# A change to a kernel

A Trainium2 kernel in raw Bass for eight cores. Each change is traced through the code before it is run; then its result is given, and at the end why.

## The inputs

From the reference program:

~~~python
kernel_name = 'mk_seq_postln_d1_jaxref_1024_c28d5e'
def setup_inputs(seed: int = 0):
    np.random.seed(seed)
    _w = jnp.asarray
    def _L0_attn_setup():
        import jax, jax.numpy as jnp
        import numpy as np
        DIM = 1024
        B, S = (4, 4096)
        key = jax.random.key(seed)
        ks = jax.random.split(key, 8)
        scale = 1.0 / np.sqrt(DIM)
        x = jax.random.normal(ks[0], (B, S, DIM), dtype=jnp.float32)
        Wk = jax.random.normal(ks[1], (DIM, DIM), dtype=jnp.float32) * scale
        Wv = jax.random.normal(ks[2], (DIM, DIM), dtype=jnp.float32) * scale
        Wr = jax.random.normal(ks[3], (DIM, DIM), dtype=jnp.float32) * scale
        Wo = jax.random.normal(ks[4], (DIM, DIM), dtype=jnp.float32) * scale
        time_decay = jax.random.normal(ks[5], (DIM,), dtype=jnp.float32) * 0.01 - 5.0
        time_first = jax.random.normal(ks[6], (DIM,), dtype=jnp.float32) * 0.01
        return {'x': x, 'Wk': Wk, 'Wv': Wv, 'Wr': Wr, 'Wo': Wo, 'time_decay': time_decay, 'time_first': time_first}
    _L0_attn_in = _L0_attn_setup()
    def _L0_ffn_setup():
        import jax, jax.numpy as jnp
        import numpy as np
        IN_F = 1024
        OUT_F = 1024
        N_EXPERTS = 8
        TOP_K = 2
        key = jax.random.key(seed)
        ks = jax.random.split(key, 5)
        scale_in = 1.0 / np.sqrt(IN_F)
        x = jax.random.normal(ks[0], (4, 2048, IN_F), dtype=jnp.float32)
        W_experts = jax.random.uniform(ks[1], (N_EXPERTS, OUT_F, IN_F), jnp.float32, -scale_in, scale_in)
        b_experts = jax.random.uniform(ks[2], (N_EXPERTS, OUT_F), jnp.float32, -scale_in, scale_in)
        W_router = jax.random.uniform(ks[3], (N_EXPERTS, IN_F), jnp.float32, -scale_in, scale_in)
        b_router = jax.random.uniform(ks[4], (N_EXPERTS,), jnp.float32, -scale_in, scale_in)
        return {'x': x, 'W_experts': W_experts, 'b_experts': b_experts, 'W_router': W_router, 'b_router': b_router}
    _L0_ffn_in = _L0_ffn_setup()
    _d = {
        "L0_attn_x": _L0_attn_in["x"],
        "L0_attn_Wk": _L0_attn_in["Wk"],
        "L0_attn_Wv": _L0_attn_in["Wv"],
        "L0_attn_Wr": _L0_attn_in["Wr"],
        "L0_attn_Wo": _L0_attn_in["Wo"],
        "L0_attn_time_decay": _L0_attn_in["time_decay"],
        "L0_attn_time_first": _L0_attn_in["time_first"],
        "L0_ffn_W_experts": _L0_ffn_in["W_experts"],
        "L0_ffn_b_experts": _L0_ffn_in["b_experts"],
        "L0_ffn_W_router": _L0_ffn_in["W_router"],
        "L0_ffn_b_router": _L0_ffn_in["b_router"],
    }
    _x0 = _d["L0_attn_x"]
    _d["L0_attn_x"] = jax.random.normal(jax.random.fold_in(jax.random.key(seed), 1), (8, 2048, 1024), dtype=_x0.dtype)
    del _x0
    return _d
~~~

## The kernel

This version passes the check below. Parts that the changes do not touch are left out, as marked.

~~~python
import numpy as np
import concourse.bass as bass
import concourse.mybir as mybir
from concourse.bass_utils import run_bass_kernel_spmd
from contextlib import ExitStack
F32 = mybir.dt.float32
BF16 = mybir.dt.bfloat16
I32 = mybir.dt.int32
AF = mybir.ActivationFunctionType
ALU = mybir.AluOpType
AX = mybir.AxisListType
T = 2048
D = 1024
DC = 8
NE = 8
NCH = 4
TT = 16
GT = (8, 4, 4)
G0 = (0, 8, 12)
EARLY = 9
NT = 39
REACH = (23, 31, NT)
TD = 11
TL = 4
PT = (29, 31, 33, 35, 37)
EPS = 1e-5
W0 = 16512
SEQ = [(c, ec) for c in (0, 1) for ec in range(DC)] + [(2, ec) for ec in range(5)]
# ... lines 29 to 31 left out
POS = {unit: u for u, unit in enumerate(SEQ)}
def build_nc():
    nc = bass.Bass("TRN2", target_bir_lowering=False)
    xh = nc.dram_tensor("xh", [NCH, 4, 128, 1024], F32, kind="ExternalInput").ap()
    xt = nc.dram_tensor("xt", [T, D], F32, kind="ExternalInput").ap()
    wp = nc.dram_tensor("wp", [DC, 3, 128, 1024], F32, kind="ExternalInput").ap()
    wo = nc.dram_tensor("wo", [D, D], F32, kind="ExternalInput").ap()
    we = nc.dram_tensor("we", [NE, D, D], F32, kind="ExternalInput").ap()
    wrt = nc.dram_tensor("wrt", [128, DC * NE], F32, kind="ExternalInput").ap()
    brt = nc.dram_tensor("brt", [128, NE], F32, kind="ExternalInput").ap()
    bex = nc.dram_tensor("bex", [NE, D], F32, kind="ExternalInput").ap()
    td = nc.dram_tensor("td", [128, DC], F32, kind="ExternalInput").ap()
    tf = nc.dram_tensor("tf", [128, DC], F32, kind="ExternalInput").ap()
    out = nc.dram_tensor("out", [T, D], F32, kind="ExternalOutput").ap()
    xs_d = nc.dram_tensor("xs_d", [NT * 128, D], BF16).ap()
    ys_d = nc.dram_tensor("ys_d", [NT * 128, D], BF16).ap()
    with ExitStack() as outer:
        def osb(name, shape, dt=F32, st=outer):
            return st.enter_context(nc.sbuf_tensor(name, shape, dt))
        def sem(name):
            return outer.enter_context(nc.semaphore(name))
# ... lines 53 to 55 left out
        W = [osb(f"W{dc}", [128, NE * 1024], BF16) for dc in range(DC)]
# ... lines 57 to 62 left out
        brt_sb = osb("brt_sb", [128, NE])
# ... lines 64 to 69 left out
        eidx = osb("eidx", [128, NE])
        kthr = osb("kthr", [128, 32])
        jidx = osb("jidx", [128, NT])
        seg = [osb(f"seg{n}", [128, 8 * n], BF16) for n in (8, 4)]
        seg.append(seg[1])
        bns = osb("bns", [128, 24])
        mv1, mv2 = osb("mv1", [128, 2 * TT]), osb("mv2", [128, 2 * TT])
        rs1 = osb("rs1", [128, TT])
# ... lines 78 to 83 left out
        lg = [osb(f"lg{g}", [128, 8 * GT[g]]) for g in range(3)]
        oh = [osb(f"oh{g}", [128, 16 * GT[g]]) for g in range(3)]
        rca, rcb = osb("rca", [128, 64]), osb("rcb", [128, 64])
        rcc = osb("rcc", [128, 128])
        rcd = osb("rcd", [128, 32])
        selb = osb("selb", [128, 64], BF16)
        incb = osb("incb", [128, 64], BF16)
        mx1, mx2 = osb("mx1", [128, TT]), osb("mx2", [128, TT])
# ... lines 92 to 99 left out
        slot = osb("slot", [128, 2 * TT], I32)
        gate = osb("gate", [128, 2 * TT])
        den = osb("den", [128, TT])
        gd = [osb(f"gd{g}", [128, 8 * GT[g]], BF16) for g in range(3)]
        with ExitStack() as ph0:
            iota_c = osb("iota_c", [128, 128], I32, ph0)
            cmpA = osb("cmpA", [128, 32 * 8], BF16, ph0)
# ... lines 107 to 114 left out
        ph1.close()
        xsT = [osb(f"xsT{i}", [128, 1024], BF16) for i in range(4)]
        yb = [osb(f"yb{i}", [128, 1024], BF16) for i in range(2)]
        g1b = [osb(f"g1b{i}", [128, 1024], BF16) for i in range(2)]
        g2b = [osb(f"g2b{i}", [128, 1024], BF16) for i in range(2)]
        rows = [osb(f"rows{i}", [128, 1024], BF16) for i in range(2)]
        bexb = osb("bexb", [NE, D], BF16)
        gT = osb("gT", [NE, 1024], BF16)
        with ExitStack() as ph2:
            cmpB = osb("cmpB", [128, 30 * 32], BF16, ph2)
        z = [osb(f"z{i}", [128, 1024]) for i in range(3)]
        psR = outer.enter_context(nc.psum_tensor("psR", [128, 512], F32))
        psY = outer.enter_context(nc.psum_tensor("psY", [128, 1024], F32))
        with ExitStack() as q1:
            psT = q1.enter_context(nc.psum_tensor("psT", [128, 1024], BF16))
        psB = outer.enter_context(nc.psum_tensor("psB", [128, 512], F32))
        with ExitStack() as q2:
            psP = [q2.enter_context(nc.psum_tensor(f"psP{i}", [128, 512], F32)) for i in range(4)]
        pr = [outer.enter_context(nc.psum_tensor(f"pr{i}", [128, 1024], F32)) for i in range(2)]
        ring = [psY] + pr
# ... lines 135 to 142 left out
        d_sc = [sem(f"d_sc{g}") for g in range(3)]
        d_xs = [sem(f"d_xs{i}") for i in range(4)]
        d_ys = [sem(f"d_ys{i}") for i in range(2)]
        d_g1 = [sem(f"d_g1_{i}") for i in range(2)]
        d_g2 = [sem(f"d_g2_{i}") for i in range(2)]
        d_rows = [sem(f"d_rows{i}") for i in range(2)]
        pe_xt, xt_ev = sem("pe_xt"), sem("xt_ev")
        d_gt = [sem(f"d_gt{i}") for i in range(TL)]
# ... lines 151 to 157 left out
        dve_step, act_step = sem("dve_step"), sem("act_step")
        pe_y, y_done, ln_done, x1_done = sem("pe_y"), sem("y_done"), sem("ln_done"), sem("x1_done")
        pe_tp, x1T_ev, pe_rt = sem("pe_tp"), sem("x1T_ev"), sem("pe_rt")
        sel_done, pe_rank, slot_done, te_done = sem("sel_done"), sem("pe_rank"), sem("slot_done"), sem("te_done")
        dl_done, ex_done, gate_done = sem("dl_done"), sem("ex_done"), sem("gate_done")
        pe_fm, yb_ev = sem("pe_fm"), sem("yb_ev")
        pe_gt, gT_ev, pe_bia, bia_done = sem("pe_gt"), sem("gT_ev"), sem("pe_bia"), sem("bia_done")
        dg_done, pe_sum = sem("dg_done"), sem("pe_sum")
        z1_done, z_done, ln2_done, o_done = sem("z1_done"), sem("z_done"), sem("ln2_done"), sem("o_done")
        def xcol(c, dc):
            o = 7 * 1024 + dc % 2 * 512
            return W[c % 2 * 4 + dc // 2][:, o:o + 512]
        def turned(j):
            return len([i for i in range(j % 4, j + 1, 4) if i not in PT])
        def fbuf(j):
            return pr[j % 2] if j < 8 else ring[(j - 8) % 3]
        def wcol(ec, kind, dc):
            n = ec * 3 + kind
            o = (4 + n // 8) * 1024 + dc * 128
            return W[n % 8][:, o:o + 128]
# ... lines 178 to 182 left out
        def _(g):
# ... lines 184 to 255 left out
            for grp in (1, 2):
                g.wait_ge(slot_done, grp + 1)
                g.wait_ge(x1_done, G0[grp] + GT[grp])
                scatter(range(G0[grp], G0[grp] + GT[grp]), d_sc[grp])
                if grp == 1:
                    g.wait_ge(pe_rt, TT)
                    g.dma_start(out=bexb[:], in_=bex[:, :]).then_inc(d_bex, 16)
            def gather(t, k, dst, s):
                rows = REACH[(t >= 8) + (t >= 12)] * 128
                g.indirect_dma_start(
                    out=dst[:], out_offset=None, in_=ys_d[0:rows, :],
                    in_offset=bass.IndirectOffsetOnAxis(ap=slot[:, k * TT + t:k * TT + t + 1], axis=0)
                ).then_inc(s, 16)
            def stored(grp):
                for i in range(2):
                    g.wait_ge(d_ys[i], 16 * len(range(i, REACH[grp], 2)))
            stored(0)
            for t in range(TD + 1):
                if t == G0[1]:
                    stored(1)
                if t >= 2:
                    g.wait_ge(z_done, t - 1)
                gather(t, 0, g1b[t % 2], d_g1[t % 2])
                gather(t, 1, g2b[t % 2], d_g2[t % 2])
            stored(2)
            for t in range(TT - TL, TT):
                gather(t, 0, gt[t - TT + TL][0], d_gt[t - TT + TL])
                gather(t, 1, gt[t - TT + TL][1], d_gt[t - TT + TL])
        @block.tensor
        def _(t):
            te_reg = t.alloc_register("te_reg")
            def unit(u):
                c, ec = SEQ[u]
                for kind in range(3):
                    done = (pe_v, pe_k, pe_r)[kind]
                    n = 3 * u + kind
                    if c == 0:
                        t.wait_ge(d_w[ec * 3 + kind], 16)
                    if c and ec == 0 and kind == 0:
                        t.wait_ge(d_x[c], 64)
                    if n >= 4:
                        t.wait_ge((v_ev, kv_done, th_ev)[(n - 4) % 3], (n - 4) // 3 + 1)
                    for dc in range(DC):
                        if n == 0 and dc % 2 == 0:
                            t.wait_ge(d_x0[dc // 2], 16)
                        ins = t.matmul(psP[n % 4][:, :], wcol(ec, kind, dc), xcol(c, dc),
                                       start=(dc == 0), stop=(dc == DC - 1))
                    ins.then_inc(done, 1)
            def omm(i):
                c = i // 4
                ps = psY if i < 12 else ring[(i - 12) % 3]
                if i == 0:
                    t.wait_ge(d_wo, 16)
                if i == 13:
                    t.wait_ge(v_ev, 32)
                    t.wait_ge(kv_done, 32)
                    t.wait_ge(th_ev, 32)
                if 1 <= i <= 12:
                    t.wait_ge(y_done, i)
                if i == 15:
                    t.wait_ge(y_done, 13)
                for dc in range(DC):
                    t.wait_ge(attn_done, POS[c, dc] + 1)
                    for h in range(2):
                        ins = t.matmul(ps[:, h * 512:(h + 1) * 512],
                                       X1[:, i * 1024 + dc * 128:i * 1024 + (dc + 1) * 128],
                                       wob[:, dc * 1024 + h * 512:dc * 1024 + (h + 1) * 512],
                                       start=(dc == 0), stop=(dc == DC - 1))
                ins.then_inc(pe_y, 1)
            def otr(i):
                t.wait_ge(x1_done, i + 1)
                if i == 0:
                    t.wait_ge(consts_done, 1)
                else:
                    t.wait_ge(x1T_ev, i)
                for dc in range(DC):
                    ins = t.transpose(psT[:, dc * 128:(dc + 1) * 128],
                                      X1[:, i * 1024 + dc * 128:i * 1024 + (dc + 1) * 128], ident[:])
                ins.then_inc(pe_tp, 1)
            def ort(i):
                t.wait_ge(x1T_ev, i + 1)
                if i == 0:
                    t.wait_ge(d_wrt, 16)
                if i == 8:
                    t.wait_ge(slot_done, 1)
                if i == 12:
                    t.wait_ge(sel_done, 2)
                for dc in range(DC):
                    ins = t.matmul(psR[:, i * 8:(i + 1) * 8], x1T[:, dc * 128:(dc + 1) * 128],
                                   wrt_sb[:, dc * 8:(dc + 1) * 8], start=(dc == 0), stop=(dc == DC - 1))
                ins.then_inc(pe_rt, 1)
            def rank(grp):
                nt = GT[grp]
                n, o = nt * 8, 128
                t.wait_ge(sel_done, grp + 1)
                if grp:
                    t.wait_ge(slot_done, grp)
                ps = psY if grp else psR
                if grp == 1:
                    t.wait_ge(y_done, TT)
                t.matmul(ps[:, o:o + n], low_q[:], selb[:, 0:n], start=True, stop=False)
                t.matmul(ps[:, o:o + n], sum_q[:], incb[:, 0:n], start=False, stop=True)
                t.matmul(ps[:, 256:264], sum_q[:], bass.AP(incb, nt - 1, [[64, 128], [nt, 8]]),
                         start=True, stop=True).then_inc(pe_rank, 1)
            def fmm(j):
# ... lines 361 to 368 left out
                if j in PT:
                    t.wait_ge(xt_ev, PT.index(j) + 1)
                else:
                    t.wait_ge(d_xs[j % 4], 16 * turned(j))
                if j < 2:
                    t.wait_ge(y_done, 14 + j)
                elif j < 8:
                    t.wait_ge(yb_ev, j - 1)
                elif j == 8:
# ... lines 378 to 397 left out
            def xtr(m):
# ... lines 399 to 403 left out
                for dc in range(DC):
                    ins = t.transpose(psT[:, dc * 128:(dc + 1) * 128], rows[m % 2][:, dc * 128:(dc + 1) * 128],
                                      ident[:])
                ins.then_inc(pe_xt, 1)
            def gtr(b):
                t.wait_ge(gate_done, (1, 3)[b])
                if b == 0:
                    t.wait_ge(x1T_ev, TT)
                else:
                    t.wait_ge(bia_done, 8)
                for k in range(8):
                    i = b * 8 + k
                    grp = (i >= 8) + (i >= 12)
                    nt = GT[grp]
                    src = bass.AP(gd[grp], i - G0[grp], [[8 * nt, 128], [nt, 8]])
                    ins = t.transpose(psT[0:8, k * 128:(k + 1) * 128], src, ident[:])
                ins.then_inc(pe_gt, 1)
            def bias(i):
                t.wait_ge(gT_ev, i // 8 + 1)
                if i == 0:
                    t.wait_ge(d_bex, 16)
                    t.wait_ge(slot_done, 3)
                else:
                    t.wait_ge(bia_done, i)
                for h, ps in ((0, psB), (1, psR)):
                    ins = t.matmul(ps[:, :], gT[:, i % 8 * 128:(i % 8 + 1) * 128], bexb[:, h * 512:(h + 1) * 512],
                                   start=True, stop=True)
                ins.then_inc(pe_bia, 1)
            def total(i):
                n = i - TD
                t.wait_ge(bia_done, TT)
                if n < 3:
                    t.wait_ge(yb_ev, NT - 2 + n)
                else:
                    t.wait_ge(o_done, i - 2)
                for h in range(2):
                    hs = slice(h * 512, (h + 1) * 512)
                    t.matmul(fbuf(NT + n)[:, hs], ident[:], X1[:, i * 1024 + h * 512:i * 1024 + (h + 1) * 512],
                             start=True, stop=False)
            def add(i):
                n = i - TD
                t.wait_ge(dg_done, n + 1)
                if i == TD:
                    t.wait_ge(d_g1[i % 2], 16 * (i // 2 + 1))
                    t.wait_ge(d_g2[i % 2], 16 * (i // 2 + 1))
                    got = (g1b[i % 2], g2b[i % 2])
                else:
                    t.wait_ge(d_gt[i - TT + TL], 32)
                    got = gt[i - TT + TL]
                for k in range(2):
                    for h in range(2):
                        hs = slice(h * 512, (h + 1) * 512)
                        ins = t.matmul(fbuf(NT + n)[:, hs], dcol_of(i, k), got[k][:, hs], start=False, stop=(k == 1))
                ins.then_inc(pe_sum, 1)
            for u in range(24):
                unit(u)
                if u >= 8 and u % 2:
                    i = u // 2 - 4
                    if i >= 2:
                        ort(i - 2)
                    if i:
                        otr(i - 1)
                    omm(i)
            unit(24)
            ort(6)
            otr(7)
# ... lines 470 to 473 left out
            omm(8)
            unit(28)
            rank(0)
            omm(9)
            unit(29)
            otr(8)
            omm(10)
            unit(30)
            ort(8)
            otr(9)
            omm(11)
            unit(31)
            ort(9)
            otr(10)
            omm(12)
            ort(10)
            otr(11)
            omm(13)
            ort(11)
            otr(12)
            omm(14)
            omm(15)
            ort(12)
            otr(13)
            for j in range(NT):
                fmm(j)
                if j == 0:
                    rank(1)
                if j == 3:
                    rank(2)
                if j == 5:
                    gtr(0)
                if 10 <= j < 18:
                    bias(j - 10)
                if j == 18:
                    gtr(1)
                if 19 <= j < 27:
                    bias(j - 11)
                if j + 2 in PT:
                    xtr(PT.index(j + 2))
            for i in range(TD, TD + 3):
                total(i)
            add(TD)
            for k in range(36):
                t.matmul(psB[:, :], ident[:], X1[:, TD * 1024:TD * 1024 + 512], start=True, stop=True)
            for i in range(TD + 1, TD + 3):
                add(i)
            for i in range(TD + 3, TT):
                total(i)
                add(i)
        @block.vector
        def _(v):
            nstep = 0
            def step(ins):
                nonlocal nstep
                nstep += 1
                ins.then_inc(dve_step, 1)
                v.wait_ge(dve_step, nstep)
            def ts(o, i, s1, op0, s2=None, op1=None):
                if op1 is None:
                    return v.tensor_scalar(out=o, in0=i, scalar1=s1, scalar2=None, op0=op0)
                return v.tensor_scalar(out=o, in0=i, scalar1=s1, scalar2=s2, op0=op0, op1=op1)
            def tt(o, a, b, op):
                return v.tensor_tensor(out=o, in0=a, in1=b, op=op)
            def unit(u):
                c, ec = SEQ[u]
                b = u % 2
                v.wait_ge(v_ev, u + 1)
                v.wait_ge(pe_k, u + 1)
                if u:
                    v.wait_ge(attn_done, u)
                tt(kv[:], psP[(3 * u + 1) % 4][:, :], vb[b][:], ALU.mult).then_inc(kv_done, 1)
                if c == 0:
                    v.memset(st[:, 0:1], 0.0)
                else:
                    v.tensor_copy(out=st[:, 0:1], in_=carry[:, ec:ec + 1])
                v.wait_ge(kv_done, u + 1)
                step(v.tensor_tensor_scan(out=st[:, 1:513], data0=bass.AP(dcol, ec, [[DC, 128], [0, 512]]),
                                          data1=kv[:], initial=0.0 if c == 0 else carry[:, ec:ec + 1],
                                          op0=ALU.mult, op1=ALU.add))
                if c < NCH - 1:
                    v.tensor_copy(out=carry[:, ec:ec + 1], in_=st[:, 512:513])
                step(v.scalar_tensor_tensor(out=kv[:], in0=kv[:], scalar=eucol[:, ec:ec + 1],
                                            in1=st[:, 0:512], op0=ALU.mult, op1=ALU.add))
                v.wait_ge(th_ev, u + 1)
                v.scalar_tensor_tensor(
                    out=bass.AP(X1, c * 4096 + ec * 128, [[TT * 1024, 128], [1024, 4], [1, 128]]),
                    in0=th[b][:].rearrange("p (i t) -> p i t", i=4), scalar=1.0,
                    in1=kv[:].rearrange("p (i t) -> p i t", i=4),
                    op0=ALU.add, op1=ALU.mult).then_inc(attn_done, 1)
            def moments(src, k, mv, neg, done):
                b = k % 2
                v.bn_stats(out=bns[:, b * 12:b * 12 + 6], in_=src[:, 0:512])
                step(v.bn_stats(out=bns[:, b * 12 + 6:b * 12 + 12], in_=src[:, 512:1024]))
                step(v.bn_aggr(out=mv[:, 2 * k:2 * k + 2], in_=bns[:, b * 12:b * 12 + 12]))
                ts(neg[:, k:k + 1], mv[:, 2 * k:2 * k + 1], -1.0, ALU.mult).then_inc(done, 1)
            def norm(i):
                ps = psY if i < 12 else ring[(i - 12) % 3]
                y = xr[i % 3]
                v.wait_ge(pe_y, i + 1)
                v.wait_ge(d_xr[i % 3], 16 * (i // 3 + 1))
                tt(y[:], ps[:, :], y[:], ALU.add).then_inc(y_done, 1)
                v.wait_ge(y_done, i + 1)
                moments(y, i, mv1, neg1, ln_done)
            def views(grp):
                nt = GT[grp]
                def et(buf, o=0):
                    return bass.AP(buf, o, [[buf.shape[1], 128], [nt, 8], [1, nt]])
# ... lines 582 to 585 left out
                def per_exp(buf, o=0):
                    return bass.AP(buf, o, [[buf.shape[1], 128], [1, 8], [0, nt]])
# ... lines 588 to 597 left out
            def top2(grp):
                nt, et, te_, per_tile, per_exp = views(grp)
                t0 = G0[grp]
                own = slice(t0, t0 + nt)
                n = nt * 8
                o = oh[grp]
                v.wait_ge(pe_rt, t0 + nt)
                step(tt(et(lg[grp]), bass.AP(psR, t0 * 8, [[512, 128], [1, 8], [8, nt]]), per_exp(brt_sb), ALU.add))
                for k, src, m in ((0, lg[grp], mx1), (1, rcb, mx2)):
                    if k:
                        step(v.scalar_tensor_tensor(out=rcb[:, 0:n], in0=o[:, 0:n], scalar=-1e30,
                                                    in1=lg[grp][:, 0:n], op0=ALU.mult, op1=ALU.add))
                    step(v.reduce_max(out=m[:, own], in_=te_(src), axis=AX.X))
                    step(tt(et(rca), et(src), per_tile(m), ALU.is_equal))
                    step(tt(et(rca), et(rca), per_exp(eidx), ALU.mult))
                    step(v.tensor_reduce(out=rf[:, own], in_=te_(rca), axis=AX.X, op=ALU.min))
                    step(tt(et(o, k * n), et(rca), per_tile(rf), ALU.is_equal))
                step(tt(selb[:, 0:n], o[:, 0:n], o[:, n:2 * n], ALU.add))
                v.tensor_tensor_scan(out=incb[:, 0:n], data0=seg[grp][:, 0:n], data1=selb[:, 0:n],
                                     initial=0.0, op0=ALU.mult, op1=ALU.add).then_inc(sel_done, 1)
            def slots(grp):
                nt, et, te_, per_tile, per_exp = views(grp)
                n = nt * 8
                here = slice(grp * 8, grp * 8 + 8)
                new = slice(8 + grp * 8, 16 + grp * 8)
                v.wait_ge(pe_rank, grp + 1)
                ps = psY if grp else psR
                rk = bass.AP(ps, 128, [[ps.shape[1], 128], [nt, 8], [1, nt]])
                if grp == 0:
                    v.wait_ge(attn_done, 29)
                    cmp3 = cmpA[:, 0:256].rearrange("p (e k) -> p e k", e=8)
                    step(tt(cmp3, bass.AP(psR, 256, [[512, 128], [1, 8], [0, 32]]),
                            bass.AP(kthr, 0, [[32, 128], [0, 8], [1, 32]]), ALU.is_ge))
                    step(v.reduce_sum(out=nfull[:], in_=cmp3[:, :, 0:16], axis=AX.X))
                    step(v.reduce_sum(out=ceil[:, 0:8], in_=cmp3[:, :, 16:32], axis=AX.X))
                    v.tensor_copy(out=segs[:, 0:8], in_=nfull[:])
                    step(tt(segs[:, 8:16], ceil[:, 0:8], nfull[:], ALU.subtract))
                    step(v.tensor_tensor_scan(out=cend[:, 0:16], data0=one32[:, 0:16], data1=segs[:, 0:16],
                                              initial=0.0, op0=ALU.mult, op1=ALU.add))
                    step(tt(cbeg[:, 0:16], cend[:, 0:16], segs[:, 0:16], ALU.subtract))
                    step(tt(tsm[:], cbeg[:, 8:16], nfull[:], ALU.subtract))
                    step(tt(delt[:, 0:8], tsm[:], cbeg[:, 0:8], ALU.subtract))
                    step(tt(et(rcb), rk, per_exp(nfull), ALU.is_ge))
                    step(tt(et(rcb), et(rcb), per_exp(delt), ALU.mult))
                    step(tt(et(rca), rk, per_exp(cbeg), ALU.add))
                    step(tt(rca[:, 0:n], rca[:, 0:n], rcb[:, 0:n], ALU.add))
                else:
                    last = slice(grp * 8 - 8, grp * 8)
                    step(tt(cnts[:, here], ps[:, 256:264], cnts[:, last], ALU.add))
                    cmp3 = cmpB[:, 0:128].rearrange("p (e k) -> p e k", e=8)
                    step(tt(cmp3, bass.AP(cnts, grp * 8, [[3 * NE, 128], [1, 8], [0, 16]]),
                            bass.AP(kthr, 16, [[32, 128], [0, 8], [1, 16]]), ALU.is_ge))
                    step(v.reduce_sum(out=ceil[:, here], in_=cmp3, axis=AX.X))
                    step(tt(segs[:, new], ceil[:, here], ceil[:, last], ALU.subtract))
                    step(v.tensor_tensor_scan(out=cend[:, new], data0=one32[:, 0:8], data1=segs[:, new],
                                              initial=cend[:, 7 + grp * 8:8 + grp * 8], op0=ALU.mult, op1=ALU.add))
                    step(tt(cbeg[:, new], cend[:, new], segs[:, new], ALU.subtract))
                    step(tt(delt[:, here], cbeg[:, new], ceil[:, last], ALU.subtract))
                    step(tt(delt[:, here], delt[:, here], tsm[:], ALU.subtract))
                    if grp == 2:
                        step(tt(delt[:, here], delt[:, here], delt[:, last], ALU.subtract))
                    step(tt(et(rcd), rk, per_exp(cnts, grp * 8 - 8), ALU.add))
                    step(tt(et(rca), et(rcd), per_exp(tsm), ALU.add))
                    for b in range(grp):
                        step(tt(et(rcb), et(rcd), per_exp(ceil, b * 8), ALU.is_ge))
                        step(tt(et(rcb), et(rcb), per_exp(delt, b * 8 + 8), ALU.mult))
                        step(tt(rca[:, 0:n], rca[:, 0:n], rcb[:, 0:n], ALU.add))
                both = pairs(grp, rca)
                if grp == 0:
                    v.tensor_copy(out=cnts[:, 0:8], in_=psR[:, 256:264])
                ts(bass.AP(slot, G0[grp], [[2 * TT, 128], [TT, 2], [1, nt]]), both, 128.0,
                   ALU.mult).then_inc(slot_done, 1)
# ... lines 670 to 682 left out
            def below(grp):
                nt, et, te_, per_tile, per_exp = views(grp)
                tt(et(rca), et(lg[grp]), per_tile(mx1), ALU.subtract).then_inc(dl_done, 1)
# ... lines 686 to 696 left out
            def bias(i):
                v.wait_ge(pe_bia, i + 1)
                if i in G0:
                    grp = G0.index(i)
                    v.wait_ge(d_sc[grp], 32 * GT[grp])
                for h, ps in ((0, psB), (1, psR)):
                    o = i * 1024 + h * 512
                    ins = tt(X1[:, o:o + 512], ps[:, :], X1[:, o:o + 512], ALU.add)
                ins.then_inc(bia_done, 1)
            def combine(i):
                zi = z[i % 3]
                if i >= 3:
                    v.wait_ge(d_out[i % 3], 16 * (i // 3))
                if i == 0:
                    v.wait_ge(bia_done, TT)
                v.wait_ge(d_g1[i % 2], 16 * (i // 2 + 1))
                v.scalar_tensor_tensor(out=zi[:], in0=g1b[i % 2][:], scalar=gate[:, i:i + 1],
                                       in1=X1[:, i * 1024:(i + 1) * 1024],
                                       op0=ALU.mult, op1=ALU.add).then_inc(z1_done, 1)
                v.wait_ge(z1_done, i + 1)
                v.wait_ge(d_g2[i % 2], 16 * (i // 2 + 1))
                v.scalar_tensor_tensor(out=zi[:], in0=g2b[i % 2][:], scalar=gate[:, TT + i:TT + i + 1], in1=zi[:],
                                       op0=ALU.mult, op1=ALU.add).then_inc(z_done, 1)
                v.wait_ge(z_done, i + 1)
                moments(zi, i, mv2, neg2, ln2_done)
            def diagonals(i):
# ... lines 723 to 725 left out
            v.memset(sum_q[:], 1.0 / 128)
            v.memset(one32[:], 1.0)
            v.memset(eps[:], EPS)
            v.memset(seg[0][:], 1.0)
            v.memset(seg[1][:], 1.0)
            v.memset(W[7][:, 3 * 1024:4 * 1024], 0.0).then_inc(zero_done, 1)
            step(v.memset(carry[:], 0.0))
            v.memset(bass.AP(seg[0], 0, [[64, 128], [8, 8]]), 0.0)
            v.memset(bass.AP(seg[1], 0, [[32, 128], [4, 8]]), 0.0)
            v.wait_ge(iota_done, 1)
            ts(kthr[:, 16:32], kthr[:, 16:32], 1.0 / 128, ALU.add)
            ts(ident[:], iota_c[:], 0.0, ALU.is_equal)
            ts(low_q[:], iota_c[:], 0.0, ALU.is_le, -1.0 / 128, ALU.mult).then_inc(consts_done, 1)
            v.wait_ge(decay_done, 1)
            for u in range(32):
                if u == POS[3, 0]:
                    v.wait_ge(d_small, 48)
                unit(u)
                if 8 <= u < 24 and u % 2:
                    norm(u // 2 - 4)
                if u == 26:
                    top2(0)
                if 27 <= u < 31:
                    norm(u - 19)
                if u == 28:
                    slots(0)
                    experts(0, EARLY, 8)
                    below(0)
                if u == 30:
                    gates(0)
            norm(12)
            norm(13)
            top2(1)
            norm(14)
            norm(15)
            slots(1)
            top2(2)
# ... lines 763 to 778 left out
        def _(s):
            nstep = 0
            def step(ins):
                nonlocal nstep
                nstep += 1
                ins.then_inc(act_step, 1)
                s.wait_ge(act_step, nstep)
# ... lines 786 to 792 left out
            def vcopy(u):
                s.wait_ge(pe_v, u + 1)
                if u >= 2:
                    s.wait_ge(kv_done, u - 1)
                s.activation(out=vb[u % 2][:], in_=psP[3 * u % 4][:, :], func=AF.Copy,
                             scale=0.5).then_inc(v_ev, 1)
            def rgate(u):
                s.wait_ge(pe_r, u + 1)
                if u >= 2:
                    s.wait_ge(attn_done, u - 1)
                s.activation(out=th[u % 2][:], in_=psP[(3 * u + 2) % 4][:, :], func=AF.Tanh,
                             scale=0.5).then_inc(th_ev, 1)
# ... lines 805 to 808 left out
            def apply(i):
                s.wait_ge(ln_done, i + 1)
                scale_shift(i, mv1, neg1, rs1, nm1, 0)
                s.activation(out=X1[:, i * 1024:(i + 1) * 1024], in_=xr[i % 3][:], func=AF.Identity,
                             scale=rs1[:, i:i + 1], bias=nm1[:, i:i + 1]).then_inc(x1_done, 1)
                if i + 3 < TT:
                    s.wait_ge(x1_done, i + 1)
                    s.dma_start(out=xr[i % 3][:], in_=xt[(i + 3) * 128:(i + 4) * 128, :]).then_inc(d_xr[i % 3], 16)
            def x1t(i):
                s.wait_ge(pe_tp, i + 1)
                if i:
                    s.wait_ge(pe_rt, i)
                s.copy(out=x1T[:], in_=psT[:, :]).then_inc(x1T_ev, 1)
            def ysb(j):
                s.wait_ge(pe_fm, j + 1)
                if j == 0:
                    s.wait_ge(x1_done, TT)
                if j >= 2:
                    s.wait_ge(d_ys[j % 2], 16 * (j // 2))
                s.copy(out=yb[j % 2][:], in_=fbuf(j)[:, :]).then_inc(yb_ev, 1)
# ... lines 829 to 840 left out
            def xtc(m):
                j = PT[m]
                s.wait_ge(pe_xt, m + 1)
                s.wait_ge(pe_fm, j - 3)
                s.copy(out=xsT[j % 4][:], in_=psT[:, :]).then_inc(xt_ev, 1)
            def ex(grp):
                n = GT[grp] * 8
                s.wait_ge(dl_done, grp + 1)
                s.activation(out=rcb[:, 0:n], in_=rca[:, 0:n], func=AF.Exp).then_inc(ex_done, 1)
            def gtc(b):
                s.wait_ge(pe_gt, b + 1)
                s.copy(out=gT[:], in_=psT[0:8, :]).then_inc(gT_ev, 1)
            def applied(i):
                s.preload_act_table_set("natural_log_exp_and_others")
                apply(i)
                s.preload_act_table_set("exp_and_others")
            for u in range(32):
                vcopy(u)
                if 12 <= u <= 24 and u % 2 == 0:
                    x1t(u // 2 - 6)
                if 10 <= u <= 24 and u % 2 == 0:
                    applied(u // 2 - 5)
                if u == 25:
                    x1t(7)
                if u >= 30:
                    x1t(u - 22)
                if u >= 28:
                    applied(u - 20)
                if u == 30:
                    ex(0)
                rgate(u)
            s.preload_act_table_set("natural_log_exp_and_others")
            x1t(10)
            apply(12)
            x1t(11)
            apply(13)
            x1t(12)
            x1t(13)
            apply(14)
            apply(15)
            x1t(14)
            x1t(15)
            nf = 0
            for j in range(NT):
                ysb(j)
                if j in (6, 7):
                    ex(j - 5)
                if j in (5, 18):
                    gtc((j - 5) // 13)
                if j + 2 in PT:
                    xtc(PT.index(j + 2))
                if j in (27, 29, 30, 31, 33, 34, 35, 37, 38):
                    final(nf)
                    nf += 1
            for i in range(nf, TT):
# ... lines 896 to 940 left out
_NC_CACHE = None
def kernel(L0_attn_x, L0_attn_Wk, L0_attn_Wv, L0_attn_Wr, L0_attn_Wo,
# ... lines 943 to 945 left out
    B = L0_attn_x.shape[0]
# ... lines 947 to 968 left out
    if _NC_CACHE is None:
        _NC_CACHE = build_nc()
# ... lines 971 to 974 left out
~~~

## The check

Each version is built for the chip and then run in the instruction-level simulator with its race detector on. The run must end, and the outputs must be finite and agree with the reference within bounds. A version can fail by a data race, a semaphore race, a deadlock, NaN or inf, wrong values, a read of memory that it has not written, or a refusal by the build. The simulator fills memory that was never written with NaN and refuses most reads of bytes that still belong to an earlier tile.

## Change 1, to the kernel above

~~~diff
--- before.py
+++ after.py
@@ -15,13 +15,13 @@
 NE = 8
 NCH = 4
 TT = 16
-GT = (8, 4, 4)
-G0 = (0, 8, 12)
+GT = (8, 5, 3)
+G0 = (0, 8, 13)
 EARLY = 9
 NT = 39
-REACH = (23, 31, NT)
+REACH = (23, 33, NT)
 TD = 11
-TL = 4
+TL = 3
 PT = (29, 31, 33, 35, 37)
 EPS = 1e-5
 W0 = 16512
@@ -70,8 +70,7 @@
         eidx = osb("eidx", [128, NE])
         kthr = osb("kthr", [128, 32])
         jidx = osb("jidx", [128, NT])
-        seg = [osb(f"seg{n}", [128, 8 * n], BF16) for n in (8, 4)]
-        seg.append(seg[1])
+        seg = [osb(f"seg{g}", [128, n], BF16) for g, n in enumerate((64, 48, 32))]
         bns = osb("bns", [128, 24])
         mv1, mv2 = osb("mv1", [128, 2 * TT]), osb("mv2", [128, 2 * TT])
         rs1 = osb("rs1", [128, TT])
@@ -85,7 +84,7 @@
         oh = [osb(f"oh{g}", [128, 16 * GT[g]]) for g in range(3)]
         rca, rcb = osb("rca", [128, 64]), osb("rcb", [128, 64])
         rcc = osb("rcc", [128, 128])
-        rcd = osb("rcd", [128, 32])
+        rcd = osb("rcd", [128, 64])
         selb = osb("selb", [128, 64], BF16)
         incb = osb("incb", [128, 64], BF16)
         mx1, mx2 = osb("mx1", [128, TT]), osb("mx2", [128, TT])
@@ -100,7 +99,7 @@
         slot = osb("slot", [128, 2 * TT], I32)
         gate = osb("gate", [128, 2 * TT])
         den = osb("den", [128, TT])
-        gd = [osb(f"gd{g}", [128, 8 * GT[g]], BF16) for g in range(3)]
+        gd = [osb(f"gd{g}", [128, n], BF16) for g, n in enumerate((64, 48, 32))]
         with ExitStack() as ph0:
             iota_c = osb("iota_c", [128, 128], I32, ph0)
             cmpA = osb("cmpA", [128, 32 * 8], BF16, ph0)
@@ -115,11 +114,16 @@
         ph1.close()
         xsT = [osb(f"xsT{i}", [128, 1024], BF16) for i in range(4)]
         yb = [osb(f"yb{i}", [128, 1024], BF16) for i in range(2)]
-        g1b = [osb(f"g1b{i}", [128, 1024], BF16) for i in range(2)]
-        g2b = [osb(f"g2b{i}", [128, 1024], BF16) for i in range(2)]
+        with ExitStack() as ph3:
+            bexb = osb("bexb", [NE, D], BF16, ph3)
+            gT = osb("gT", [NE, 1024], BF16, ph3)
+        g1b, g2b = [], []
+        for i in range(3):
+            g1b.append(osb(f"g1b{i}", [128, 1024], BF16))
+            g2b.append(osb(f"g2b{i}", [128, 1024], BF16))
+        g1b.append(g1b.pop(0))
+        g2b.append(g2b.pop(0))
         rows = [osb(f"rows{i}", [128, 1024], BF16) for i in range(2)]
-        bexb = osb("bexb", [NE, D], BF16)
-        gT = osb("gT", [NE, 1024], BF16)
         with ExitStack() as ph2:
             cmpB = osb("cmpB", [128, 30 * 32], BF16, ph2)
         z = [osb(f"z{i}", [128, 1024]) for i in range(3)]
@@ -143,8 +147,9 @@
         d_sc = [sem(f"d_sc{g}") for g in range(3)]
         d_xs = [sem(f"d_xs{i}") for i in range(4)]
         d_ys = [sem(f"d_ys{i}") for i in range(2)]
-        d_g1 = [sem(f"d_g1_{i}") for i in range(2)]
-        d_g2 = [sem(f"d_g2_{i}") for i in range(2)]
+        d_g1 = [sem(f"d_g1_{i}") for i in range(3)]
+        d_g2 = [sem(f"d_g2_{i}") for i in range(3)]
+        d_g12 = sem("d_g12")
         d_rows = [sem(f"d_rows{i}") for i in range(2)]
         pe_xt, xt_ev = sem("pe_xt"), sem("xt_ev")
         d_gt = [sem(f"d_gt{i}") for i in range(TL)]
@@ -158,6 +163,7 @@
         dve_step, act_step = sem("dve_step"), sem("act_step")
         pe_y, y_done, ln_done, x1_done = sem("pe_y"), sem("y_done"), sem("ln_done"), sem("x1_done")
         pe_tp, x1T_ev, pe_rt = sem("pe_tp"), sem("x1T_ev"), sem("pe_rt")
+        lg_done = sem("lg_done")
         sel_done, pe_rank, slot_done, te_done = sem("sel_done"), sem("pe_rank"), sem("slot_done"), sem("te_done")
         dl_done, ex_done, gate_done = sem("dl_done"), sem("ex_done"), sem("gate_done")
         pe_fm, yb_ev = sem("pe_fm"), sem("yb_ev")
@@ -169,6 +175,10 @@
             return W[c % 2 * 4 + dc // 2][:, o:o + 512]
         def turned(j):
             return len([i for i in range(j % 4, j + 1, 4) if i not in PT])
+        def group(i):
+            return (i >= G0[1]) + (i >= G0[2])
+        def obuf(i):
+            return psY if i < 11 else pr[i % 2]
         def fbuf(j):
             return pr[j % 2] if j < 8 else ring[(j - 8) % 3]
         def wcol(ec, kind, dc):
@@ -261,9 +271,8 @@
                     g.wait_ge(pe_rt, TT)
                     g.dma_start(out=bexb[:], in_=bex[:, :]).then_inc(d_bex, 16)
             def gather(t, k, dst, s):
-                rows = REACH[(t >= 8) + (t >= 12)] * 128
                 g.indirect_dma_start(
-                    out=dst[:], out_offset=None, in_=ys_d[0:rows, :],
+                    out=dst[:], out_offset=None, in_=ys_d[0:REACH[group(t)] * 128, :],
                     in_offset=bass.IndirectOffsetOnAxis(ap=slot[:, k * TT + t:k * TT + t + 1], axis=0)
                 ).then_inc(s, 16)
             def stored(grp):
@@ -273,10 +282,15 @@
             for t in range(TD + 1):
                 if t == G0[1]:
                     stored(1)
-                if t >= 2:
-                    g.wait_ge(z_done, t - 1)
-                gather(t, 0, g1b[t % 2], d_g1[t % 2])
-                gather(t, 1, g2b[t % 2], d_g2[t % 2])
+                if t == 2:
+                    g.wait_ge(bia_done, TT)
+                if t >= 3:
+                    g.wait_ge(z_done, t - 2)
+                gather(t, 0, g1b[t % 3], d_g1[t % 3])
+                gather(t, 1, g2b[t % 3], d_g2[t % 3])
+            g.wait_ge(pe_xt, len(PT))
+            gather(TD + 1, 0, rows[0], d_g12)
+            gather(TD + 1, 1, rows[1], d_g12)
             stored(2)
             for t in range(TT - TL, TT):
                 gather(t, 0, gt[t - TT + TL][0], d_gt[t - TT + TL])
@@ -303,17 +317,17 @@
                     ins.then_inc(done, 1)
             def omm(i):
                 c = i // 4
-                ps = psY if i < 12 else ring[(i - 12) % 3]
+                ps = obuf(i)
                 if i == 0:
                     t.wait_ge(d_wo, 16)
-                if i == 13:
+                if i == 11:
                     t.wait_ge(v_ev, 32)
                     t.wait_ge(kv_done, 32)
                     t.wait_ge(th_ev, 32)
-                if 1 <= i <= 12:
+                if 1 <= i <= 10:
                     t.wait_ge(y_done, i)
-                if i == 15:
-                    t.wait_ge(y_done, 13)
+                if i >= 13:
+                    t.wait_ge(y_done, i - 1)
                 for dc in range(DC):
                     t.wait_ge(attn_done, POS[c, dc] + 1)
                     for h in range(2):
@@ -338,8 +352,8 @@
                     t.wait_ge(d_wrt, 16)
                 if i == 8:
                     t.wait_ge(slot_done, 1)
-                if i == 12:
-                    t.wait_ge(sel_done, 2)
+                if i == G0[2]:
+                    t.wait_ge(lg_done, 2)
                 for dc in range(DC):
                     ins = t.matmul(psR[:, i * 8:(i + 1) * 8], x1T[:, dc * 128:(dc + 1) * 128],
                                    wrt_sb[:, dc * 8:(dc + 1) * 8], start=(dc == 0), stop=(dc == DC - 1))
@@ -352,7 +366,7 @@
                     t.wait_ge(slot_done, grp)
                 ps = psY if grp else psR
                 if grp == 1:
-                    t.wait_ge(y_done, TT)
+                    t.wait_ge(y_done, 11)
                 t.matmul(ps[:, o:o + n], low_q[:], selb[:, 0:n], start=True, stop=False)
                 t.matmul(ps[:, o:o + n], sum_q[:], incb[:, 0:n], start=False, stop=True)
                 t.matmul(ps[:, 256:264], sum_q[:], bass.AP(incb, nt - 1, [[64, 128], [nt, 8]]),
@@ -371,7 +385,7 @@
                 else:
                     t.wait_ge(d_xs[j % 4], 16 * turned(j))
                 if j < 2:
-                    t.wait_ge(y_done, 14 + j)
+                    t.wait_ge(y_done, 15 + j)
                 elif j < 8:
                     t.wait_ge(yb_ev, j - 1)
                 elif j == 8:
@@ -413,9 +427,9 @@
                     t.wait_ge(bia_done, 8)
                 for k in range(8):
                     i = b * 8 + k
-                    grp = (i >= 8) + (i >= 12)
+                    grp = group(i)
                     nt = GT[grp]
-                    src = bass.AP(gd[grp], i - G0[grp], [[8 * nt, 128], [nt, 8]])
+                    src = bass.AP(gd[grp], i - G0[grp], [[gd[grp].shape[1], 128], [nt, 8]])
                     ins = t.transpose(psT[0:8, k * 128:(k + 1) * 128], src, ident[:])
                 ins.then_inc(pe_gt, 1)
             def bias(i):
@@ -444,9 +458,12 @@
                 n = i - TD
                 t.wait_ge(dg_done, n + 1)
                 if i == TD:
-                    t.wait_ge(d_g1[i % 2], 16 * (i // 2 + 1))
-                    t.wait_ge(d_g2[i % 2], 16 * (i // 2 + 1))
-                    got = (g1b[i % 2], g2b[i % 2])
+                    t.wait_ge(d_g1[i % 3], 16 * (i // 3 + 1))
+                    t.wait_ge(d_g2[i % 3], 16 * (i // 3 + 1))
+                    got = (g1b[i % 3], g2b[i % 3])
+                elif i == TD + 1:
+                    t.wait_ge(d_g12, 32)
+                    got = rows
                 else:
                     t.wait_ge(d_gt[i - TT + TL], 32)
                     got = gt[i - TT + TL]
@@ -457,12 +474,21 @@
                 ins.then_inc(pe_sum, 1)
             for u in range(24):
                 unit(u)
-                if u >= 8 and u % 2:
-                    i = u // 2 - 4
+                if u in (10, 12, 14, 16):
+                    i = u // 2 - 5
                     if i >= 2:
                         ort(i - 2)
                     if i:
                         otr(i - 1)
+                    omm(i)
+                if u == 17:
+                    ort(2)
+                    omm(4)
+                    otr(3)
+                if u in (19, 21, 23):
+                    i = u // 2 - 4
+                    ort(i - 2)
+                    otr(i - 1)
                     omm(i)
             unit(24)
             ort(6)
@@ -474,16 +500,16 @@
             omm(8)
             unit(28)
             rank(0)
-            omm(9)
             unit(29)
             otr(8)
-            omm(10)
+            omm(9)
             unit(30)
             ort(8)
+            unit(31)
             otr(9)
+            omm(10)
+            ort(9)
             omm(11)
-            unit(31)
-            ort(9)
             otr(10)
             omm(12)
             ort(10)
@@ -492,9 +518,9 @@
             ort(11)
             otr(12)
             omm(14)
-            omm(15)
             ort(12)
             otr(13)
+            omm(15)
             for j in range(NT):
                 fmm(j)
                 if j == 0:
@@ -503,21 +529,21 @@
                     rank(2)
                 if j == 5:
                     gtr(0)
-                if 10 <= j < 18:
-                    bias(j - 10)
-                if j == 18:
+                if 7 <= j < 15:
+                    bias(j - 7)
+                if j == 15:
                     gtr(1)
-                if 19 <= j < 27:
-                    bias(j - 11)
+                if 16 <= j < 24:
+                    bias(j - 8)
                 if j + 2 in PT:
                     xtr(PT.index(j + 2))
             for i in range(TD, TD + 3):
                 total(i)
             add(TD)
-            for k in range(36):
+            add(TD + 1)
+            for k in range(28):
                 t.matmul(psB[:, :], ident[:], X1[:, TD * 1024:TD * 1024 + 512], start=True, stop=True)
-            for i in range(TD + 1, TD + 3):
-                add(i)
+            add(TD + 2)
             for i in range(TD + 3, TT):
                 total(i)
                 add(i)
@@ -568,7 +594,7 @@
                 step(v.bn_aggr(out=mv[:, 2 * k:2 * k + 2], in_=bns[:, b * 12:b * 12 + 12]))
                 ts(neg[:, k:k + 1], mv[:, 2 * k:2 * k + 1], -1.0, ALU.mult).then_inc(done, 1)
             def norm(i):
-                ps = psY if i < 12 else ring[(i - 12) % 3]
+                ps = obuf(i)
                 y = xr[i % 3]
                 v.wait_ge(pe_y, i + 1)
                 v.wait_ge(d_xr[i % 3], 16 * (i // 3 + 1))
@@ -602,7 +628,9 @@
                 n = nt * 8
                 o = oh[grp]
                 v.wait_ge(pe_rt, t0 + nt)
-                step(tt(et(lg[grp]), bass.AP(psR, t0 * 8, [[512, 128], [1, 8], [8, nt]]), per_exp(brt_sb), ALU.add))
+                tt(et(lg[grp]), bass.AP(psR, t0 * 8, [[512, 128], [1, 8], [8, nt]]), per_exp(brt_sb),
+                   ALU.add).then_inc(lg_done, 1)
+                v.wait_ge(lg_done, grp + 1)
                 for k, src, m in ((0, lg[grp], mx1), (1, rcb, mx2)):
                     if k:
                         step(v.scalar_tensor_tensor(out=rcb[:, 0:n], in0=o[:, 0:n], scalar=-1e30,
@@ -709,13 +737,13 @@
                     v.wait_ge(d_out[i % 3], 16 * (i // 3))
                 if i == 0:
                     v.wait_ge(bia_done, TT)
-                v.wait_ge(d_g1[i % 2], 16 * (i // 2 + 1))
-                v.scalar_tensor_tensor(out=zi[:], in0=g1b[i % 2][:], scalar=gate[:, i:i + 1],
+                v.wait_ge(d_g1[i % 3], 16 * (i // 3 + 1))
+                v.scalar_tensor_tensor(out=zi[:], in0=g1b[i % 3][:], scalar=gate[:, i:i + 1],
                                        in1=X1[:, i * 1024:(i + 1) * 1024],
                                        op0=ALU.mult, op1=ALU.add).then_inc(z1_done, 1)
                 v.wait_ge(z1_done, i + 1)
-                v.wait_ge(d_g2[i % 2], 16 * (i // 2 + 1))
-                v.scalar_tensor_tensor(out=zi[:], in0=g2b[i % 2][:], scalar=gate[:, TT + i:TT + i + 1], in1=zi[:],
+                v.wait_ge(d_g2[i % 3], 16 * (i // 3 + 1))
+                v.scalar_tensor_tensor(out=zi[:], in0=g2b[i % 3][:], scalar=gate[:, TT + i:TT + i + 1], in1=zi[:],
                                        op0=ALU.mult, op1=ALU.add).then_inc(z_done, 1)
                 v.wait_ge(z_done, i + 1)
                 moments(zi, i, mv2, neg2, ln2_done)
@@ -726,12 +754,12 @@
             v.memset(sum_q[:], 1.0 / 128)
             v.memset(one32[:], 1.0)
             v.memset(eps[:], EPS)
-            v.memset(seg[0][:], 1.0)
-            v.memset(seg[1][:], 1.0)
+            for g in range(3):
+                v.memset(seg[g][:], 1.0)
             v.memset(W[7][:, 3 * 1024:4 * 1024], 0.0).then_inc(zero_done, 1)
             step(v.memset(carry[:], 0.0))
-            v.memset(bass.AP(seg[0], 0, [[64, 128], [8, 8]]), 0.0)
-            v.memset(bass.AP(seg[1], 0, [[32, 128], [4, 8]]), 0.0)
+            for g in range(3):
+                v.memset(bass.AP(seg[g], 0, [[seg[g].shape[1], 128], [GT[g], 8]]), 0.0)
             v.wait_ge(iota_done, 1)
             ts(kthr[:, 16:32], kthr[:, 16:32], 1.0 / 128, ALU.add)
             ts(ident[:], iota_c[:], 0.0, ALU.is_equal)
@@ -741,22 +769,25 @@
                 if u == POS[3, 0]:
                     v.wait_ge(d_small, 48)
                 unit(u)
-                if 8 <= u < 24 and u % 2:
+                if u in (10, 12, 14, 16):
+                    norm(u // 2 - 5)
+                if u in (17, 19, 21, 23):
                     norm(u // 2 - 4)
                 if u == 26:
                     top2(0)
-                if 27 <= u < 31:
-                    norm(u - 19)
+                if u == 27:
+                    norm(8)
                 if u == 28:
                     slots(0)
+                if u == 29:
+                    norm(9)
                     experts(0, EARLY, 8)
                     below(0)
                 if u == 30:
                     gates(0)
-            norm(12)
-            norm(13)
+            for i in range(10, 15):
+                norm(i)
             top2(1)
-            norm(14)
             norm(15)
             slots(1)
             top2(2)
@@ -856,26 +887,28 @@
                 s.preload_act_table_set("exp_and_others")
             for u in range(32):
                 vcopy(u)
-                if 12 <= u <= 24 and u % 2 == 0:
+                if u in (13, 15, 17):
                     x1t(u // 2 - 6)
-                if 10 <= u <= 24 and u % 2 == 0:
+                if u in (18, 20, 22, 24):
+                    x1t(u // 2 - 6)
+                if u in (11, 13, 15, 17):
+                    applied(u // 2 - 5)
+                if u in (18, 20, 22, 24):
                     applied(u // 2 - 5)
                 if u == 25:
                     x1t(7)
-                if u >= 30:
-                    x1t(u - 22)
-                if u >= 28:
-                    applied(u - 20)
+                if u == 30:
+                    x1t(8)
+                if u in (28, 30):
+                    applied(u // 2 - 6)
                 if u == 30:
                     ex(0)
                 rgate(u)
             s.preload_act_table_set("natural_log_exp_and_others")
-            x1t(10)
-            apply(12)
-            x1t(11)
-            apply(13)
-            x1t(12)
-            x1t(13)
+            x1t(9)
+            for i in range(10, 14):
+                apply(i)
+                x1t(i)
             apply(14)
             apply(15)
             x1t(14)
@@ -885,11 +918,11 @@
                 ysb(j)
                 if j in (6, 7):
                     ex(j - 5)
-                if j in (5, 18):
-                    gtc((j - 5) // 13)
+                if j in (5, 15):
+                    gtc((j - 5) // 10)
                 if j + 2 in PT:
                     xtc(PT.index(j + 2))
-                if j in (27, 29, 30, 31, 33, 34, 35, 37, 38):
+                if j in (27, 28, 30, 31, 32, 34, 35, 36, 38):
                     final(nf)
                     nf += 1
             for i in range(nf, TT):
~~~

### Trace

**Step 1. Hunks in order.**
- Constants: GT (8,5,3), G0 (0,8,13), REACH[1] 33, TL 3.
- `seg`, `gd` get padded pitches 64/48/32; `rcd` grows to 64.
- `bexb`, `gT` move into `ph3`, whose bytes the first `g1b`/`g2b` pair reuses; that pair rotates to index 2.
- `d_g1`, `d_g2` become three; `d_g12`, `lg_done` are new; `group`, `obuf` are new.
- Pool: three gather slots, a `bia_done` wait at t=2, tile 12 gathered into `rows`.
- PE: `omm` banks and waits, `ort` at 13, `rank(1)` wait, `fmm` y_done, `gtr` pitch, `add(12)`, a new issue order, bias eight from j=7 and eight from j=16.
- DVE: norms, `top2`, `slots` and `experts` move; seg memsets loop.
- ACT: x1t/applied reordered, `gtc(1)` at j=15, finals moved.

**Step 2. Are the group capacities right?** Each expert adds at most one partial tile. Group 0: 8·256/128 = 16, and eight remainders that sum to a whole number of tiles add at most 7, so 23. Through group 1: 13·2 = 26, plus 7 = 33. All: 32+7 = 39. REACH is exact. Tile 12 has `group(12)` = 1, so its slots lie below row 33·128.

**Step 3. Pitches.** For nt=5, n=40. `incb` columns 4, 9, …, 39 are the segment ends; `seg[1]` is zeroed at 0, 5, …, 35 with pitch 48, and the scan takes `[:, 0:40]`. Rank writes columns 128..167 and 256..263 of one bank. `rca`, `rcb` and `rcd` hold 64. `et` takes `buf.shape[1]`, and `gtr` now does too. `gates`, `pairs` and part of `views` are left out, so their pitch use stays unseen.

**Step 4. Aliased bytes.** Before: six 2048-byte buffers, four gather buffers, two rows, `bexb`, `gT`. After: six, three gather pairs, two rows. Both are 14·2048, so `cmpB` and `z` keep their place after `ph1.close()`. The fixed part grows by 96 (seg) + 128 (rcd) + 32 (gd) = 256 bytes. The total cannot be formed, since declarations are left out.
The index-2 pair lies on `bexb` and `gT`. Their last readers are the bias matmuls; `g.wait_ge(bia_done, TT)` at t=2 comes after `pe_bia` 16, so the overwrite is ordered. The `bexb` load waits for `pe_rt` 16, which reaches back through every x1T copy and apply. That closes use of the old phase-1 bytes by the attention.

**Step 5. Gather counts.** Slot 2 takes t=2,5,8,11, giving 64; `add(11)` waits 16·(11//3+1) = 64. Combine(3) waits 32 on slot 0. Gather t=3 waits z_done 1, meaning combine(0) has read its slot; t=11 waits z_done 9, combine(8). For `rows`, `g.wait_ge(pe_xt, len(PT))` follows all five turns. `d_g12` is awaited only at the full 32; the Trainium skill's DMA page warns that a smaller count can be met before one of two DMAs in flight on one semaphore has landed. Tile 12 comes after stored(1), awaited at t=8.

**Step 6. PSUM banks.** psY carries omm 0..10, pr[i%2] carries 11..15. omm(11) first waits v_ev, kv_done and th_ev 32, so all psP reads are finished. omm(13) waits y_done 12 for norm(11) on pr[1]; omm(15) waits 14. fmm(0) on pr[0] waits 15 (norm 14), fmm(1) waits 16. rank(1) on psY waits y_done 11, its last norm being 10.
In psR, ort(13) waits `lg_done` 2, raised by the logits read itself, and ort(12) precedes that read through `pe_rt` 13. bias(0) waits slot_done 3.

**Step 7. psB lies over psT, since `q1` is closed first. Do the earlier biases collide?** bias(0) at j=7 waits gT_ev 1, after gtc(0) read psT. gtr(1) at j=15 waits bia_done 8. bias(8) waits gT_ev 2. gtc(1) overwrites `gT` only after gtr(1), hence after bias 0..7. xtr(0) stays at j=27, its wait left out; the last bias moved earlier, from j=26 to j=23. The dummy matmuls come after total(11), which waits yb_ev 37, after xtc(4).

**Step 8. Does the early schedule close a cycle?** PE u=10: omm(0) needs attn_done 8. DVE u=10: norm(0). ACT u=11: vcopy(11), applied(0). PE u=12: unit(12) needs th_ev 11, v_ev 12, kv_done 12, all available, then otr(0), omm(1). PE u=14: ort(0) needs x1t(0), at ACT u=13.
PE u=17: ort(2) needs x1t(2), at ACT u=17 after vcopy(17); omm(4) needs attn_done 16 and y_done 4; otr(3) needs applied(3), also ACT u=17 and fed by norm(3) at DVE u=16. ACT u=18: x1t(3), applied(4), fed by norm(4). u=23: ort(5), otr(6), omm(7), fed by ACT u=22. No ring.

**Step 9. The late schedule.** otr(8) after unit(29) needs applied(8) at ACT u=28, fed by norm(8) at DVE u=27. omm(9) feeds norm(9) at DVE u=29, then below(0). PE unit(30) needs kv_done 30, ahead of norm(9). ACT u=30: x1t(8), applied(9), ex(0); ort(8) needs x1t(8) and slot_done 1. unit(31) needs kv_done 31, from DVE unit(30), whose kv product precedes its th_ev wait.
otr(9), omm(10), ort(9): x1t(9) is first after ACT's loop. Then apply(10)/x1t(10) pair with otr(10)/ort(10), through otr(13). top2(1) sits after norm(14) and needs pe_rt 13: ort(12) is issued after omm(14), which needs only y_done 13. norm(15) follows top2(1), and omm(15) needs y_done 14 only. The callers of ort(13..15) lie in unshown lines.

**Step 10. Tail.** gtc(1) on ACT at j=15 waits gtr(1), issued before fmm(16). gtr(1) needs gate_done 3; ex(2) runs on ACT at j=7, after fmm(7). bias(1) at j=8 needs DVE past its unshown order; ex(1) and ex(2) are reachable by then. bias 8 and 13 wait for d_sc, whose scatters precede every Pool gather.
final(8) at j=38 needs combine(8), gather(8), stored(1): `d_ys[0]` 272, `d_ys[1]` 256, tiles up to 32, already past ysb(32). total(14) waits o_done 12 for the slot of n=0.

**Step 11. Operands and moved reads.** `gt` indices are 0..2 for tiles 13..15; where `gt` lies is left out. If it included `rows` within its first three pairs, tile 12 would be overwritten, but nothing printed shows that. experts(0) moves to u=29, after norm(9), whose `v.wait_ge(y_done, i + 1)` is met by an instruction later than unit 29's last read.

**Step 12. Weighing.** No printed line gives a fault. The riskiest access is the index-2 gather over `bexb`/`gT`, closed by the wait on bia_done 16. The residue is the unseen `gt` placement, the pitch in `gates`, and 256 bytes of space. The forecast is a pass.

Verdict before the run: it passes the check (chance of passing: 77 in 100).

### Result

The version passed the check. It also gave the right result on a Trainium2 chip.

## Why change 1 passed

A near version failed with a data race:

~~~text
RaceCondition: Single-core race (core 0)
READ(ys_d) without proper synchronization with prior op WRITE(ys_d) that updates d_ys0 to 304, but this READ only waited on d_ys0 >= 272. Both are SDMA packets (numbered per (queue, engine) ring, over the whole run, in the order their producers registered them): prior is packets on HWDGE queue of SP (qSPDynamicHW) engines 0,1,2,3,4,5,6,7,8,9,10,11,12,13,14,15 (#82 on engine 0); current is packet #164 on SWDGE queue 0 (qPoolDynamic) engine 13: different DMA queues, and nothing but a waited semaphore orders packets across queues. Remedy: wait the earlier DMA's semaphore before issuing the later  [cut]
[cut]
~~~

From that version to this one:

~~~diff
--- before.py
+++ after.py
@@ -16,11 +16,11 @@
 NCH = 4
 TT = 16
-GT = (8, 4, 4)
-G0 = (0, 8, 12)
+GT = (8, 5, 3)
+G0 = (0, 8, 13)
 EARLY = 9
 NT = 39
-REACH = (23, 31, NT)
+REACH = (23, 33, NT)
 TD = 11
-TL = 4
+TL = 3
 PT = (29, 31, 33, 35, 37)
 EPS = 1e-5
@@ -71,5 +71,5 @@
         kthr = osb("kthr", [128, 32])
         jidx = osb("jidx", [128, NT])
-        seg = [osb(f"seg{g}", [128, 8 * GT[g]], BF16) for g in range(3)]
+        seg = [osb(f"seg{g}", [128, n], BF16) for g, n in enumerate((64, 48, 32))]
         bns = osb("bns", [128, 24])
         mv1, mv2 = osb("mv1", [128, 2 * TT]), osb("mv2", [128, 2 * TT])
@@ -85,5 +85,5 @@
         rca, rcb = osb("rca", [128, 64]), osb("rcb", [128, 64])
         rcc = osb("rcc", [128, 128])
-        rcd = osb("rcd", [128, 32])
+        rcd = osb("rcd", [128, 64])
         selb = osb("selb", [128, 64], BF16)
         incb = osb("incb", [128, 64], BF16)
@@ -100,5 +100,5 @@
         gate = osb("gate", [128, 2 * TT])
         den = osb("den", [128, TT])
-        gd = [osb(f"gd{g}", [128, 8 * GT[g]], BF16) for g in range(3)]
+        gd = [osb(f"gd{g}", [128, n], BF16) for g, n in enumerate((64, 48, 32))]
         with ExitStack() as ph0:
             iota_c = osb("iota_c", [128, 128], I32, ph0)
@@ -430,5 +430,5 @@
                     grp = group(i)
                     nt = GT[grp]
-                    src = bass.AP(gd[grp], i - G0[grp], [[8 * nt, 128], [nt, 8]])
+                    src = bass.AP(gd[grp], i - G0[grp], [[gd[grp].shape[1], 128], [nt, 8]])
                     ins = t.transpose(psT[0:8, k * 128:(k + 1) * 128], src, ident[:])
                 ins.then_inc(pe_gt, 1)
@@ -760,5 +760,5 @@
             step(v.memset(carry[:], 0.0))
             for g in range(3):
-                v.memset(bass.AP(seg[g], 0, [[8 * GT[g], 128], [GT[g], 8]]), 0.0)
+                v.memset(bass.AP(seg[g], 0, [[seg[g].shape[1], 128], [GT[g], 8]]), 0.0)
             v.wait_ge(iota_done, 1)
             ts(kthr[:, 16:32], kthr[:, 16:32], 1.0 / 128, ALU.add)
~~~

The place most easily broken is the gather of tile 12 into `rows`, issued before `stored(2)`. `GT = (8, 5, 3)` and `G0 = (0, 8, 13)` make `group(12)` 1. The source is then `ys_d[0:REACH[group(t)] * 128, :]` with 33·128 rows, that is stores 0 to 32. `stored(1)` waits for `d_ys[0]` 16·17 = 272 and `d_ys[1]` 16·16 = 256: exactly those stores.

The near version had `G0 = (0, 8, 12)`, so `group(12)` was 2 and the declared source ran to 39·128 rows. Its `stored(1)` asked only 256 and 240. The message's store at `d_ys0` 304 is the nineteenth even one, tile 36. The reported 272 was likely inherited through `z_done` 9, `d_out` and `final(5)` after `ysb(34)`; `final` is left out. The cut message does not name the gather, but of the printed gathers only tile 12's early pair fits. The gathers before it declare at most 31·128 rows, which end before store 36. The tail loop, which with `TL = 4` took tiles 12 to 15 there, follows `stored(2)`, and that waits for `d_ys[0]` 320.

The deciding rule is in the message: only a waited semaphore orders packets of different DMA queues. The DMA page agrees. The simulator and chip results are separate, and both are good.

The trace in hindsight. The forecast was right. Step 2 decided it with "`group(12)` = 1, so its slots lie below row 33·128", and step 5 added that tile 12 comes after `stored(1)`. The recount gives 16 + 7 = 23, 26 + 7 = 33 and 32 + 7 = 39.

Step 12 ranked the `bexb`/`gT` overlay as riskiest; its closure by `bia_done` 16 also stands.

Steps 3, 4, 7, 9 and 11 rest partly on left-out lines: `gates` and `pairs`, the phase-1 buffers, the waits of `xtr`, the callers of `ort(13)` to `ort(15)`, and where `gt` lies. The pass settles the doubts about space, pitch in `gates` and `gt` placement for this version.

To carry over. When a gather from a DRAM buffer is issued earlier than the wait for its last stores, compute the row range in which its slots can lie and check that the waited counts cover every store in that range; here the tile's group index sets the range, and the last `stored` call before the gather sets the counts.
